# A change to a kernel

A Trainium2 kernel in raw Bass. Each change is traced through the code before it is run; then its result is given, and at the end why.

## The inputs

The reference program's inputs, by name, type and shape:

~~~text
x: float32 [16, 64, 256]
ctx_2048: float32 [16, 64, 256]
mask_BxS2_bk0: bool [16, 64]
L0_attn_Wq: float32 [256, 256]
L0_attn_Wk: float32 [256, 256]
L0_attn_Wv: float32 [256, 256]
L0_attn_Wo: float32 [256, 256]
L0_ffn_w_router: float32 [8, 256]
L0_ffn_wg: float32 [8, 640, 256]
L0_ffn_wu: float32 [8, 640, 256]
L0_ffn_wd: float32 [8, 256, 640]
L0_ffn_sg: float32 [2, 640, 256]
L0_ffn_su: float32 [2, 640, 256]
L0_ffn_sd: float32 [2, 256, 640]
L1_attn_Wq: float32 [256, 256]
L1_attn_Wk: float32 [256, 64]
L1_attn_Wv: float32 [256, 64]
L1_attn_Wo: float32 [256, 256]
L1_attn_lam: float32 [16]
L1_ffn_router_w: float32 [16, 256]
L1_ffn_expert_bias: float32 [16]
L1_ffn_gate_proj: float32 [16, 256, 224]
L1_ffn_up_proj: float32 [16, 256, 224]
L1_ffn_down_proj: float32 [16, 224, 256]
~~~

## The kernel

This version passes the check below. Parts that the changes do not touch are left out, as marked.

~~~python
from contextlib import ExitStack
import numpy as np
import concourse.bass as bass
from concourse import mybir
F32 = mybir.dt.float32
F32R = mybir.dt.float32r
BF16 = mybir.dt.bfloat16
U8 = mybir.dt.uint8
ALU = mybir.AluOpType
ACT = mybir.ActivationFunctionType
AX = mybir.AxisListType.X
P = 128
BATCH, SEQ, D = 16, 64, 256
TOKENS = BATCH * SEQ
TILES = TOKENS // P
C = D // P
B2 = P // SEQ
HEADS, HD = 16, 16
PAIRS = HEADS // 2
CH = HEADS // C
KV = 4
JP = 2
# ... lines 23 to 26 left out
SB, G4 = 4, 4
E0, SHARED0, I0, TOP0 = 8, 2, 640, 2
# ... lines 29 to 31 left out
BLOCKS0 = (TOKENS * TOP0 - E0) // P + E0
# ... lines 33 to 42 left out
K_ID, K_COS, K_SIN0, K_SIN1, K_H16, K_B8, K_CAUSAL, K_TRI0, K_TRI1, K_ONE4, K_COS1, K_TOK, K_REG, K_PAD = (
    0, 128, 144, 160, 176, 184, 192, 256, 320, 576, 580, 596, 604, 620)
K_ALL = 621
R_BLK, R_UP, R_ALL = 0, 48, 176
# ... lines 47 to 53 left out
class Steps:
    def __init__(self, eng, sem, per_round):
        self.eng, self.sem, self.per_round = eng, sem, per_round
    def start(self, i, n=0):
        self.base, self.n = i * self.per_round, n
    def done(self, ins):
        ins.then_inc(self.sem, 1)
        self.n += 1
    def wait(self):
        self.eng.wait_ge(self.sem, self.base + self.n)
    def end(self):
        assert self.n == self.per_round, (self.n, self.per_round)
def bc(ap, axis, n):
    ap = ap.unsqueeze(axis)
    shape = list(ap.shape)
    shape[axis] = n
    return ap.broadcast_to(shape)
def decoder_kernel(nc, x, consts, routing, w_attn0, ctx_rows, ctx_cols, ctx_lhs, mask, w_shared0, w_routed0, w_attn1, lam, bias1, w_ffn1,
                   out, ctx_dram, rows0_dram, y0_dram, rows1_dram, y1_dram):
    with ExitStack() as whole:
        X = whole.enter_context(nc.sbuf_tensor("X", [P, TILES, D], F32))
# ... lines 75 to 95 stand in the diff
    other = bc(scores[:, :, :], 2, E)
    own = bc(scores[:, :, :], 3, E)
    c4 = cmp[:, :].rearrange("p (t e f) -> p t e f", t=TILES, e=E)
    q4 = eq[:, :].rearrange("p (t e f) -> p t e f", t=TILES, e=E)
    nc.vector.tensor_tensor(c4, other, own, ALU.is_gt)
    step.done(nc.vector.tensor_tensor(q4, other, own, ALU.is_equal))
# ... lines 102 to 122 left out
def place_tokens(nc, dve, step, KR, tri, n_experts, top, n_blocks, sel, comb, prefix, count, more, nb, base, wide, dst, m, low,
                 destf, dest, wk, ebf, eb):
    E = n_experts
# ... lines 126 to 139 left out
    step.done(nc.vector.scalar_tensor_tensor(out=dst[:, :, :], in0=bc(base[:, :], 1, TILES), scalar=float(P), in1=prefix,
                                             op0=ALU.mult, op1=ALU.add))
    step.wait()
    nc.vector.scalar_tensor_tensor(out=m[:, :, :], in0=sel, scalar=-FAR, in1=dst[:, :, :], op0=ALU.mult, op1=ALU.add)
    after = wide[:, 0:n_blocks * E].rearrange("p (b e) -> p b e", e=E)
# ... lines 145 to 158 left out
        step.done(nc.vector.scalar_tensor_tensor(out=m[:, :, :], in0=hit[:, :, :], scalar=2 * FAR, in1=m[:, :, :],
                                                 op0=ALU.mult, op1=ALU.add))
# ... lines 161 to 168 left out
def attention0(nc, x, consts, routing, w_attn, ctx_rows, ctx_cols, mask, X, XN, xh, xl, K, KR, ps, dest, wk, eb, rows_dram,
# ... lines 170 to 172 left out
    with ctx:
        def sb(name, shape, dt=F32):
            return ctx.enter_context(nc.sbuf_tensor("a_" + name, shape, dt))
        def slots(name, shape, dt=F32):
            return [sb(f"{name}{s}", shape, dt) for s in range(2)]
        def sem(name):
            semaphores.append(nc.alloc_semaphore("a_" + name))
            return semaphores[-1]
        W = sb("W", [P, C, A_ALL])
        idb = sb("idb", [P, P], BF16)
        causal = sb("causal", [P, SEQ], BF16)
# ... lines 184 to 196 left out
        upper = sb("upper", [P, P], BF16)
# ... lines 198 to 221 left out
        Vbd = slots("Vbd", [P, B2, PAIRS, 2 * HD])
# ... lines 223 to 235 left out
        loaded = sem("loaded")
        ctx_loaded = [sem(f"ctx_loaded{s}") for s in range(2)]
        set_up = sem("set_up")
        bufs_set = sem("bufs_set")
# ... lines 240 to 288 left out
        ident = K[:, K_ID:K_ID + P]
        PAIRS_OF_TILES = TILES // 2
# ... lines 291 to 325 left out
        def _(pool):
# ... lines 327 to 342 left out
            for i in range(PAIRS_OF_TILES + 1):
                own, last = i < PAIRS_OF_TILES, i > 0
# ... lines 345 to 357 left out
        def _(dve):
# ... lines 359 to 444 left out
            for i in range(PAIRS_OF_TILES + 1):
                own, last = i < PAIRS_OF_TILES, i > 0
# ... lines 447 to 512 left out
        def _(act):
            def keep_xT(i, s, k):
                act.wait_ge(xn_turned[k], i * 2 + s + 1)
                at = (bank(s, 0)[:, 0:D], side(s)[:, 0:D], side(s)[:, D:2 * D])[k]
                to = xT[s] if k == 0 else xT1[s]
                nc.scalar.copy(to[:], at.rearrange("p (c t) -> p c t", c=C)).then_inc(xT_ready[k], 1)
            def place_v(i, s):
                act.wait_ge(v_ready, i * 2 + s + 1)
                for h in range(2):
                    at = slice(h * SEQ, (h + 1) * SEQ)
                    src = ps[at, 3 * s + 2, 0:B2 * P].rearrange("p (b n d) -> p b n d", b=B2, n=PAIRS)
                    ins = nc.scalar.copy(Vbd[s][at, :, :, h * HD:(h + 1) * HD], src)
# ... lines 525 to 552 left out
            for i in range(PAIRS_OF_TILES + 1):
                own, last = i < PAIRS_OF_TILES, i > 0
# ... lines 555 to 589 left out
        def _(pe):
            def turn_xn(i, s, k):
# ... lines 592 to 594 left out
                at = (bank(s, 0)[:, 0:D], side(s)[:, 0:D], side(s)[:, D:2 * D])[k]
# ... lines 596 to 613 left out
            def turn_qk(i, s):
                pe.wait_ge(rope_ready, i * 2 + s + 1)
                for n, (at_bank, done) in enumerate([(0, qT_turned), (1, kT_turned)]):
                    for c in range(C):
                        at = n * D + c * P
# ... lines 619 to 662 left out
            def x_turn_probs(i, s):
                pe.wait_ge(x_probs_ready, i * 2 + s + 1)
                nc.tensor.transpose(side(s)[:, D + P:2 * D], xp[s][:], ident).then_inc(x_pT_turned, 1)
# ... lines 666 to 674 left out
            pe.wait_ge(loaded, 16 * (4 + B2))
            pe.wait_ge(set_up, 1)
            for i in range(PAIRS_OF_TILES + 1):
                own, last = i < PAIRS_OF_TILES, i > 0
# ... lines 679 to 711 left out
                for s in range(2):
                    if own:
                        project_out(i, s)
            pe.wait_ge(chosen_ready, 1)
            nc.tensor.matmul(ps[:, 0, 0:TILES * E0], upper[:], chosen[:], start=True, stop=False, skip_group_check=True)
# ... lines 717 to 719 left out
            for t in range(TILES):
# ... lines 721 to 727 stand in the diff
    LEAD, LAG = 2, 2
    W_SLOTS, H_SLOTS = 4, 4
    GU = 2 * C * P
    WC = GU + D
    R_SLOTS, X_SLOTS = 3, 6
    PARTS = [(0, 256), (256, 256), (512, 128)]
    PER = len(PARTS)
    RU = BLOCKS0 * PER
# ... lines 736 to 741 stand in the diff
        def sem(name):
            semaphores.append(nc.alloc_semaphore(f"{tag}_{name}"))
            return semaphores[-1]
# ... lines 745 to 753 left out
        rw = [sb(f"rw{n}", [P, RW]) for n in range(R_SLOTS)]
        xs = [sb(f"xs{n}", [P, D]) for n in range(X_SLOTS)]
        xT = [sb(f"xT{n}", [P, C, P]) for n in range(2)]
        gate = [sb(f"gate{n}", [P, 256]) for n in range(2)]
# ... lines 758 to 764 stand in the diff
        wl_ready = sem("wl_ready")
# ... lines 766 to 785 left out
        h_kept = sem("h_kept")
# ... lines 787 to 794 stand in the diff
        @block.sync
        def _(sp):
            for j in range(SHARED_CHUNKS):
                if j >= W_SLOTS:
# ... lines 799 to 804 stand in the diff
                    sp.wait_ge(r_down, PER * (b - R_SLOTS + 1))
                sp.dma_start(rw[b % R_SLOTS][:], w_routed[expert]).then_inc(rw_loaded[b % R_SLOTS], 16)
            def load_rows(b):
                if b >= X_SLOTS:
                    sp.wait_ge(x_turned, b - X_SLOTS + 1)
                sp.dma_start(xs[b % X_SLOTS][:], rows_dram[b * P:(b + 1) * P]).then_inc(xs_loaded[b % X_SLOTS], 16)
            def store_block(b):
                sp.wait_ge(y_kept, b + 1)
                sp.dma_start(y_dram[b * P:(b + 1) * P], ys[b % 2][:]).then_inc(y_stored[b % 2], 16)
            for b in range(R_SLOTS):
                load_weights(b)
            sp.wait_ge(scattered, 16 * TILES * TOP0)
            for b in range(X_SLOTS):
                load_rows(b)
            for b in range(BLOCKS0):
                if b + X_SLOTS < BLOCKS0:
                    load_rows(b + X_SLOTS)
# ... lines 822 to 841 stand in the diff
                act.wait_ge(w_loaded[j % W_SLOTS], 16 * (j // W_SLOTS + 1))
                if j >= W_SLOTS:
                    act.wait_ge(down_done, (j - W_SLOTS + 1) * HALVES)
                nc.scalar.copy(wh[j % W_SLOTS][:], raw[j % W_SLOTS][:]).then_inc(wh_ready, 1)
            def high_h(u):
# ... lines 847 to 849 left out
                nc.scalar.copy(hh[u % H_SLOTS][:], h[u % H_SLOTS][:]).then_inc(hh_ready, 1)
# ... lines 851 to 863 left out
            for t in range(HALVES):
                nc.scalar.copy(oT[0][t][:], acc[0][t]).then_inc(oT_act, 1)
            def keep_hT(u):
                n = PARTS[u % PER][1]
                act.wait_ge(h_turned, u + 1)
# ... lines 869 to 875 stand in the diff
                    act.wait_ge(r_h, u - 1)
# ... lines 877 to 882 left out
        def _(dve):
            def split(j):
                dve.wait_ge(wh_ready, j + 1)
                nc.vector.tensor_tensor(wl[j % W_SLOTS][:], raw[j % W_SLOTS][:], wh[j % W_SLOTS][:].bitcast(F32),
                                        ALU.subtract).then_inc(wl_ready, 1)
            def low_h(u):
                dve.wait_ge(hh_ready, u + 1)
                nc.vector.tensor_tensor(hl[u % H_SLOTS][:], h[u % H_SLOTS][:], hh[u % H_SLOTS][:].bitcast(F32),
                                        ALU.subtract).then_inc(hl_ready, 1)
# ... lines 892 to 908 left out
            def keep_x(b):
                dve.wait_ge(x_turned, b + 1)
                if b >= 2:
                    dve.wait_ge(r_scored, (b - 1) * PER)
                nc.vector.tensor_copy(xT[b % 2][:].rearrange("p c t -> p (c t)"), ps[:, 6, 0:D]).then_inc(x_kept, 1)
            def keep_y(b):
                dve.wait_ge(r_down, PER * (b + 1))
# ... lines 916 to 923 stand in the diff
                    dve.wait_ge(h_turned, u - 1)
                nc.vector.tensor_tensor(rh[u % 2][:, 0:n], gate[u % 2][:, 0:n], ps[:, u % 4, n:2 * n], ALU.mult).then_inc(r_h, 1)
                if i == 0 and b + 1 < BLOCKS0:
                    keep_x(b + 1)
                if u >= D_LAG and (u - D_LAG) % PER == PER - 1:
                    keep_y((u - D_LAG) // PER)
            keep_y(BLOCKS0 - 1)
# ... lines 931 to 943 stand in the diff
                nc.tensor.matmul(dst, hi, rhs_hi, start=first, stop=False, **kw)
                nc.tensor.matmul(dst, hi, rhs_lo, start=False, stop=False, **kw)
                return nc.tensor.matmul(dst, lo, rhs_hi, start=False, stop=last, **kw)
            def gate_up(u):
                j, t = u // HALVES, u % HALVES
                w = j % W_SLOTS
                tok = slice(t * HT, (t + 1) * HT)
# ... lines 951 to 955 left out
                for n, done in ((0, gate_ready), (1, up_ready)):
                    for c in range(C):
                        at = slice((n * C + c) * P, (n * C + c + 1) * P)
# ... lines 959 to 961 left out
            def down(u):
# ... lines 963 to 966 left out
                for c in range(C):
                    at = slice(GU + c * P, GU + (c + 1) * P)
# ... lines 969 to 992 left out
            def routed_gate_up(u):
                b, i = u // PER, u % PER
                at, n = PARTS[i]
# ... lines 996 to 1013 left out
            def routed_down(u):
                b, i = u // PER, u % PER
                at, n = PARTS[i]
# ... lines 1017 to 1040 left out
            for t in range(TILES):
                if t >= 4:
                    pe.wait_ge(x_added, t - 3)
                else:
                    pe.wait_ge(r_h, RU)
                for c in range(C):
                    part = oT[c][t // 4][:, (t % 4) * P:(t % 4 + 1) * P]
# ... lines 1048 to 1054 stand in the diff
    BLK = 2 * KV
    SC = (HD // 2) ** -0.5
    XSC = 8.0 ** -0.5
    QROWS, KROWS = 96, 96 + G4
# ... lines 1059 to 1061 left out
    SU = SB * C * 2
# ... lines 1063 to 1067 left out
    VS = 32
    assert sorted(M_TURN + G_TURN) == list(range(TURNS))
    with ctx:
        def sb(name, shape, dt=F32):
            return ctx.enter_context(nc.sbuf_tensor("b_" + name, shape, dt))
        def slots(name, shape, dt=F32):
            return [sb(f"{name}{s}", shape, dt) for s in range(2)]
        def sem(name):
            semaphores.append(nc.alloc_semaphore("b_" + name))
            return semaphores[-1]
        W = sb("W", [P, C, W_ALL])
        idb = sb("idb", [P, P], BF16)
        sel = sb("sel", [P, SB, 2, 3, 32], F32R)
        causal = sb("causal", [P, SEQ], BF16)
# ... lines 1082 to 1098 left out
        dest = slots("dest", [P, TOP1], mybir.dt.int32)
        row = slots("row", [P, ROW1])
        chosen = sb("chosen", [P, TILES * E1], BF16)
        upper = sb("upper", [P, P], BF16)
# ... lines 1103 to 1110 left out
        after = sb("after", [P, MORE1, E1])
# ... lines 1112 to 1130 left out
        Vbd = slots("Vbd", [P, B2, 2, 2 * HD])
# ... lines 1132 to 1134 left out
        w = slots("w", [P, UNITS, KV])
        d = slots("d", [P, UNITS, KV, SEQ])
# ... lines 1137 to 1145 stand in the diff
        vraw = slots("vraw", [P, C, GT * 8])
        VT = slots("VT", [P, C * SB, G4, VS])
        PX = [sb(f"PX{n}", [P, C, D]) for n in range(RING)]
        ret = sb("ret", [P, 2, D])
# ... lines 1150 to 1158 stand in the diff
        rstd_ready = [sem(f"rstd_ready{k}") for k in range(3)]
        xn_ready = [sem(f"xn_ready{k}") for k in range(3)]
# ... lines 1161 to 1164 left out
        x_added = sem("x_added")
# ... lines 1166 to 1184 left out
        pT_ready = [sem(f"pT_ready{h}") for h in range(2)]
        pv_ready = sem("pv_ready")
# ... lines 1187 to 1196 stand in the diff
        q_spread = sem("q_spread")
        q_ready = sem("q_ready")
# ... lines 1199 to 1214 left out
        ones_set = sem("ones_set")
# ... lines 1216 to 1222 left out
        ident = K[:, K_ID:K_ID + P]
# ... lines 1224 to 1227 left out
        def _(sp):
            sp.dma_start(W[:], w_attn).then_inc(loaded, 16)
            sp.dma_start(biast[:], bc(bias, 0, P)).then_inc(loaded, 16)
            for jj in range(2):
                sp.dma_start(lamt[jj * SEQ:(jj + 1) * SEQ], bc(lam[jj], 0, SEQ)).then_inc(loaded, 16)
            def load_v(t, s):
                sp.dma_start(vraw[s][:], ctx_lhs[t]).then_inc(ctx_loaded[s], 16)
            def place_ctx(t, s):
                for n, part in enumerate((0, 1, 0)):
                    for g in range(G4):
# ... lines 1238 to 1253 stand in the diff
                    sp.wait_ge(vt_ready, i * 2 + s - 1)
                    load_v(i * 2 + s, s)
                    sp.wait_ge(ret_ready, i * 2 + s - 1)
                    place_ctx(i * 2 + s, s)
            for n in range(W_SLOTS1):
                sp.dma_start(rw[n][:], w_ffn[n]).then_inc(w_loaded[n], 16)
# ... lines 1260 to 1262 left out
        def _(pool):
            step = Steps(pool, pool_step, 0)
# ... lines 1265 to 1280 stand in the diff
                n = 2 if k == 2 else t % 2
                pool.wait_ge(var_ready[k], t + 1)
# ... lines 1283 to 1294 left out
            def differences(t, b):
# ... lines 1296 to 1303 left out
                nc.gpsimd.tensor_tensor(d[s][:, u].rearrange("p u g k -> p (u g) k"), e4[:, :, 0], e4[:, :, 1],
                                        ALU.subtract).then_inc(diff_ready, 1)
# ... lines 1306 to 1321 left out
            def scatter(t):
# ... lines 1323 to 1326 left out
                for k in range(TOP1):
                    pool.indirect_dma_start(rows_dram.rearrange("b p d -> (b p) d"),
                                            bass.IndirectOffsetOnAxis(ap=dest[t % 2][:, k:k + 1], axis=0), row[t % 2][:], None
                                            ).then_inc(scattered[t % 2], 16)
            for n in SPAN:
                e_, a_, b_, c_ = tiles(n)
                differences(a_, 1)
# ... lines 1334 to 1344 stand in the diff
                differences(e_, 0)
            scatter(TILES - 1)
        @block.vector
        def _(dve):
# ... lines 1349 to 1377 stand in the diff
                step.done(nc.vector.bn_aggr(mv[n][:], stats[n][:]))
                step.wait()
# ... lines 1380 to 1385 stand in the diff
                    return
                s = t % 2
                dve.wait_ge(qk_ready, t + 1)
                src = ps[:, 1, 0:320]
                nc.vector.tensor_tensor(qk[s][:].rearrange("p (h d) -> p h d", d=HD), src.rearrange("p (h d) -> p h d", d=HD),
                                        bc(K[:, K_COS1:K_COS1 + HD], 1, HEADS + KV), ALU.mult)
                q4 = src.rearrange("p (h e d) -> p h e d", e=2, d=HD // 2)
                sin = bc(K[:, K_SIN1:K_SIN1 + HD], 1, HEADS + KV).rearrange("p h (e d) -> p h e d", e=2)
# ... lines 1394 to 1401 left out
            def shift(t, k):
# ... lines 1403 to 1411 left out
                nc.vector.tensor_tensor(eu, sc, bc(m, 2, SEQ), ALU.subtract).then_inc(shifted, 1)
# ... lines 1413 to 1438 left out
            def add_attention(t):
# ... lines 1440 to 1442 left out
                nc.vector.tensor_tensor(X[:, t, :], ps[:, 1, 0:D], X[:, t, :], ALU.add).then_inc(x_added, 1)
                dve.wait_ge(x_added, t + 1)
                normalise(X[:, t, :], t % 2, 1)
            def query_rows(t):
# ... lines 1447 to 1450 left out
                nc.vector.tensor_scalar(xq[:], X[:, t, :], mv[s][:, 0:1], rstd[s][:], ALU.subtract, ALU.mult).then_inc(xn_ready[1], 1)
            def query_low(t):
# ... lines 1453 to 1456 left out
                nc.vector.tensor_tensor(xq_lo[:], xq[:], xq_hi[:].bitcast(F32), ALU.subtract).then_inc(xq_low, 1)
# ... lines 1458 to 1487 left out
            def take_logits(t):
# ... lines 1489 to 1493 left out
                if 0 < t < TILES - 1:
                    dve.wait_ge(prefixed, t)
                    nc.vector.tensor_tensor(slot_at[1 - s][:], ps[:, OUT, D:D + E1], K[:, K_REG:K_REG + E1], ALU.add).then_inc(slots_read, 1)
# ... lines 1497 to 1533 left out
            def assign_blocks():
# ... lines 1535 to 1560 left out
                nc.vector.tensor_copy(eb[:], ebf[:])
                b_steps.done(nc.vector.tensor_tensor(rbf[:], rbf[:], KR[:, R_BLK + 1:R_BLK + 1 + MORE1], ALU.add))
                b_steps.wait()
                nc.vector.tensor_scalar(rb[:], rbf[:], float(SPARE1), None, ALU.min)
                nc.vector.tensor_tensor(own[:, FIXED1:BLOCKS1], bc(ebf[:], 2, E1), bc(iota, 1, MORE1), ALU.is_equal)
                b_steps.end()
# ... lines 1567 to 1573 stand in the diff
                add_cross(c_)
# ... lines 1575 to 1580 stand in the diff
                query_low(a_)
                place_k(e_)
                maxima(b_, 6)
                expert_probs(c_)
                shift(e_, 0)
                shift(e_, 1)
                maxima(b_, 7)
                shift(e_, 2)
                shift(e_, 3)
# ... lines 1590 to 1595 stand in the diff
                pick(c_)
            take_slots(TILES - 1)
            assign_blocks()
        @block.scalar
        def _(act):
            def apply_norm(t, k):
# ... lines 1602 to 1608 left out
                nc.scalar.activation(to, X[:, t, :], ACT.Identity, bias=shift_by[n][:], scale=rstd[n][:]).then_inc(xn_ready[k], 1)
            def keep_xT(t, k):
# ... lines 1611 to 1614 left out
                nc.scalar.copy(to[:], ps[:, bank, 0:D].rearrange("p (c t) -> p c t", c=C)).then_inc(xT_ready[k], 1)
            def place_v(t):
# ... lines 1617 to 1622 stand in the diff
                    ins = nc.scalar.copy(Vbd[t % 2][at, :, :, h * HD:(h + 1) * HD], src)
                ins.then_inc(v_placed, 1)
            def keep_qT(t):
# ... lines 1626 to 1628 left out
                nc.scalar.copy(qT[t % 2][:].rearrange("p j h q -> p (j h q)"), ps[:, 0, 0:D]).then_inc(qT_ready, 1)
            def exps(t, b):
# ... lines 1631 to 1633 left out
                eb = e[t % 2][:, b * JP:(b + 1) * JP].rearrange("p u g h k -> p (u g h k)")
                nc.scalar.activation(eb, eb, ACT.Exp, scale=SC).then_inc(exp_ready, 1)
# ... lines 1636 to 1641 left out
            def keep_pT(t, h):
# ... lines 1643 to 1645 left out
                nc.scalar.copy(PT[t % 2][:, 2 * h:2 * h + 2].rearrange("p u g q -> p (u g q)"), ps[:, 1 - h, :]).then_inc(pT_ready[h], 1)
            def keep_aT(t):
# ... lines 1648 to 1650 left out
                nc.scalar.copy(aT[t % 2][:], ps[:, 2, 0:D].rearrange("p (c t) -> p c t", c=C)).then_inc(aT_ready, 1)
            def copy_v(t):
                if t is None:
# ... lines 1654 to 1659 stand in the diff
                vr = vraw[s][:].rearrange("p c (b h j d) -> p (c b) h j d", b=SB // 2, h=2, j=G4)
                for h in range(2):
                    ins = nc.scalar.copy(vt[:, :, h, :, 16 * h:16 * h + 8], vr[:, :, h])
                ins.then_inc(vt_ready, 1)
            def query_high(t):
# ... lines 1665 to 1667 left out
                nc.scalar.copy(xq_hi[:], xq[:]).then_inc(xq_high, 1)
            def keep_q(t):
# ... lines 1670 to 1672 left out
                nc.scalar.copy(Q[t % 2][0:QROWS].rearrange("p b m -> p (b m)"),
                               ps[0:QROWS, FIRST:FIRST + 2, :].rearrange("p u n -> p (u n)")).then_inc(q_ready, 1)
            def keep_max(t, b):
# ... lines 1676 to 1678 left out
                nc.scalar.copy(Q[t % 2][QROWS:KROWS, b], ps[QROWS:KROWS, RETS + M_TURN[b] % 2, 0:D]).then_inc(turn_read, 1)
# ... lines 1680 to 1687 left out
            def keep_ret(t):
# ... lines 1689 to 1691 left out
                nc.scalar.copy(ret[:], ps[:, OUT, :].rearrange("p (k m) -> p k m", k=2)).then_inc(ret_ready, 1)
            def exp_logits(t):
                if t is None:
                    return
# ... lines 1696 to 1704 stand in the diff
                keep_aT(a_)
                keep_max(b_, 1)
                x_exp(b_, 3)
                copy_v(a_)
# ... lines 1709 to 1714 stand in the diff
                keep_qT(e_)
                x_exp(b_, 5)
                x_exp(b_, 6)
                exp_logits(c_)
                keep_max(b_, 2)
# ... lines 1720 to 1723 left out
                exps(e_, 0)
# ... lines 1725 to 1742 left out
        def _(pe):
# ... lines 1744 to 1755 left out
            def project(t):
# ... lines 1757 to 1760 left out
                if t > 0:
                    pe.wait_ge(x_added, t)
# ... lines 1763 to 1776 left out
            def turn_qk(t):
# ... lines 1778 to 1787 left out
                for b in range(B2):
                    rows = slice(b * SEQ, (b + 1) * SEQ)
                    mm = nc.tensor.matmul(ps[rows, 1, 0:SEQ], qk[s][rows, D:D + SEQ], ident[rows, rows],
                                          start=True, stop=True, tile_position=(b * SEQ, b * SEQ))
                mm.then_inc(kT_turned, 1)
            def score(t, j):
                if t is None:
# ... lines 1795 to 1800 stand in the diff
                    pe.wait_ge(v_placed, t + 1)
                    pe.wait_ge(shifted, t * UNITS + 1)
                for b in range(B2):
                    bank = ps[:, (j * B2 + b) % 3, :]
                    nc.tensor.matmul(bank.rearrange("p (h k) -> p h k", k=SEQ), idb[:], bc(causal[:], 1, BLK),
                                     start=True, stop=False)
                for b in range(B2):
                    rows = slice(b * SEQ, (b + 1) * SEQ)
# ... lines 1809 to 1812 left out
            def turn_probs(t, b):
# ... lines 1814 to 1816 left out
                for n in range(4):
                    part = d[t % 2][:, b * JP + n // 2, 2 * (n % 2):2 * (n % 2) + 2].rearrange("p g k -> p (g k)")
# ... lines 1819 to 1840 left out
            def spread_q(t):
# ... lines 1842 to 1847 stand in the diff
                for b in range(SB):
                    at = slice(b % 2 * D, (b % 2 + 1) * D)
                    for n in range(2):
                        mm = nc.tensor.matmul(ps[0:QROWS, FIRST + b // 2, at], sel[:, b, n].rearrange("p n r -> p (n r)"),
# ... lines 1852 to 1875 left out
            def second_scores(t, g):
# ... lines 1877 to 1879 left out
                pe.wait_ge(turn_read, t * TURNS + (M_TURN[g // G4] + 1 if g % G4 == 0 else G_TURN[g] - 1))
# ... lines 1881 to 1886 left out
            def weigh_ctx(t, n):
# ... lines 1888 to 1896 left out
                for c in range(C):
                    for g in range(n * GROUP, (n + 1) * GROUP):
                        if c == 0:
                            pe.wait_ge(turn_read, t * TURNS + G_TURN[g] + 1)
                        block_of, j = g // G4, g % G4
                        r, at = 32 * j, block_of // 2 * D
                        mm = nc.tensor.matmul(ps[r:r + 32, OUT, at:at + D], VT[s][:, c * SB + block_of, j, :], PX[g % RING][:, c, :],
                                              start=(block_of % 2 == 0 and c == 0), stop=(block_of % 2 == 1 and c == C - 1),
                                              tile_position=(0, r))
                mm.then_inc(pvx_done, 1)
# ... lines 1907 to 1912 stand in the diff
                        mm = nc.tensor.matmul(ps[64 * k:64 * k + 64, OUT, q * D:(q + 1) * D], selr[:, q], ret[:, k],
                                              start=True, stop=True, tile_position=(0, 64 * k))
                mm.then_inc(ret_spread, 1)
            def count_in_front(t, at):
                pe.wait_ge(chosen_ready, t + 1)
                if t == 0:
                    pe.wait_ge(ones_set, 1)
# ... lines 1920 to 1922 left out
            def route(t):
# ... lines 1924 to 1928 left out
                for c in range(C):
                    mm = nc.tensor.matmul(ps[:, OUT, 0:E1], cT[:, c, :], W[:, c, W_R:W_R + E1],
# ... lines 1931 to 1937 stand in the diff
                score(a_, 0)
# ... lines 1939 to 1996 left out
def sparse_experts(nc, tag, w_dram, rows_dram, y_dram, X, K, KR, ps, rw, w_loaded, eb, rb, own, out):
    ctx = ExitStack()
    semaphores = list(w_loaded)
    W_SLOTS, X_SLOTS, Y_SLOTS, A_SLOTS = 2 * W_SLOTS1, 10, 4, 4
    GU, HID = 2 * I1, 2 * P
    DN = C * GU
    with ctx:
        def sb(name, shape, dt=F32):
            return ctx.enter_context(nc.sbuf_tensor(f"{tag}_{name}", shape, dt))
        def sem(name):
            semaphores.append(nc.alloc_semaphore(f"{tag}_{name}"))
            return semaphores[-1]
        rw = rw + [sb(f"rw{n}", [P, W1]) for n in range(W_SLOTS1, W_SLOTS)]
        w_loaded = w_loaded + [sem(f"w_loaded{n}") for n in range(W_SLOTS1, W_SLOTS)]
# ... lines 2011 to 2041 left out
        x_added = sem("x_added")
        stored = sem("stored")
        block = ctx.enter_context(nc.Block())
        ident = K[:, K_ID:K_ID + P]
        @block.sync
        def _(sp):
# ... lines 2048 to 2055 left out
            def load_rows(b):
                if b < FIXED1:
                    at = b * REGION1
                else:
                    at = sp.value_load(rb[0:1, b - FIXED1:b - FIXED1 + 1], min_val=0, max_val=SPARE1)
# ... lines 2061 to 2085 left out
        def _(pool):
            for n in range(2):
                ins = nc.gpsimd.memset(h[n][:, I1:HID], 0.0)
# ... lines 2089 to 2223 left out
    for at, n in ((K_TRI0, E0), (K_TRI1, E1)):
# ... lines 2225 to 2253 left out
        e, at, gu = len(gate), 0, []
# ... lines 2255 to 2265 left out
    w_attn1 = np.concatenate([wq1, a["L1_attn_Wk"], a["L1_attn_Wv"], wo1, a["L1_ffn_router_w"].T], axis=1)
# ... lines 2267 to 2295 left out
~~~

## The check

Each version is built for the chip and then run in the instruction-level simulator with its race detector on. The run must end, and the outputs must be finite and agree with the reference within bounds. A version can fail by a data race, a semaphore race, a deadlock, NaN or inf, wrong values, a read of memory that it has not written, or a refusal by the build. The simulator fills memory that was never written with NaN and refuses most reads of bytes that still belong to an earlier tile. The race detector takes semaphore waits and drains, with what follows from them, as order. Queue order serves between TensorE's matmuls and transposes, except in the row-tile case below; on another engine it does not order a compute instruction's write after an earlier compute instruction's read, whatever the distance. It also counts as data races, when nothing orders them, two engines on one PSUM bank and 32-partition quadrant, reads included; two matmuls from different row tiles of one tiling mode into one bank and quadrant; and two Pool instructions in which different Q7 cores both read or both write the same 16 partitions, the cores being counted from each operand's start partition. A wait on an engine's compute instruction covers its earlier compute instructions. Most reads of SBUF or PSUM bytes last written under another tensor's name are refused, padding included.

## Change 1, to the kernel above

~~~diff
--- before.py
+++ after.py
@@ -75,21 +75,23 @@
         K = whole.enter_context(nc.sbuf_tensor("K", [P, K_ALL], F32))
         KR = whole.enter_context(nc.sbuf_tensor("KR", [P, R_ALL], F32))
         ps = whole.enter_context(nc.psum_tensor("ps", [P, 8, 512], F32))
+        dest0 = whole.enter_context(nc.sbuf_tensor("dest0", [P, TOP0, TILES], mybir.dt.int32))
+        wk0 = whole.enter_context(nc.sbuf_tensor("wk0", [P, TOP0, TILES], F32))
         with nc.sbuf_tensor("XN", [P, TILES, D], F32) as XN, \
                 nc.sbuf_tensor("xh", [P, C, TOKENS], F32R) as xh, \
                 nc.sbuf_tensor("xl", [P, C, TOKENS], F32R) as xl, \
-                nc.sbuf_tensor("dest0", [P, TOP0, TILES], mybir.dt.int32) as dest0, \
-                nc.sbuf_tensor("wk0", [P, TOP0, TILES], F32) as wk0, \
                 nc.sbuf_tensor("eb0", [P, BLOCKS0], mybir.dt.int32) as eb0:
             attention0(nc, x, consts, routing, w_attn0, ctx_rows, ctx_cols, mask, X, XN, xh, xl, K, KR, ps, dest0, wk0, eb0, rows0_dram,
                        rows1_dram)
-            routed_experts(nc, "f0", w_shared0, w_routed0, rows0_dram, y0_dram, X, XN, xh, xl, K, ps, dest0, wk0, eb0)
+            routed_experts(nc, "f0", w_shared0, w_routed0, rows0_dram, y0_dram, X, XN, xh, xl, K, ps, dest0, eb0,
+                           ctx_rows, ctx_dram)
         eb1 = whole.enter_context(nc.sbuf_tensor("eb1", [P, MORE1], mybir.dt.int32))
         rb1 = whole.enter_context(nc.sbuf_tensor("rb1", [P, MORE1], mybir.dt.int32))
         own1 = whole.enter_context(nc.sbuf_tensor("own1", [P, BLOCKS1, E1], F32))
         rw1 = [whole.enter_context(nc.sbuf_tensor(f"rw1{n}", [P, W1], F32)) for n in range(W_SLOTS1)]
         w1_loaded = [nc.alloc_semaphore(f"w1_loaded{n}") for n in range(W_SLOTS1)]
-        attention1(nc, w_attn1, ctx_rows, ctx_lhs, lam, bias1, X, K, KR, ps, ctx_dram, rows1_dram, w_ffn1, rw1, w1_loaded, eb1, rb1, own1)
+        attention1(nc, w_attn1, ctx_lhs, lam, bias1, X, K, KR, ps, ctx_dram, y0_dram, dest0, wk0, rows1_dram, w_ffn1, rw1, w1_loaded, eb1, rb1,
+                   own1)
         sparse_experts(nc, "f1", w_ffn1, rows1_dram, y1_dram, X, K, KR, ps, rw1, w1_loaded, eb1, rb1, own1, out)
 def rank_and_combine(nc, dve, step, scores, tri, n_experts, top, cmp, eq, rank, sums, comb):
     E = n_experts
@@ -721,7 +723,8 @@
                 mm = nc.tensor.matmul(ps[:, 1, 0:E0], ones[:], chosen[:, t * E0:(t + 1) * E0], start=(t == 0), stop=(t == TILES - 1))
             mm.then_inc(counted, 1)
     end_program(nc, semaphores)
-def routed_experts(nc, tag, w_shared, w_routed, rows_dram, y_dram, X, XN, xh, xl, K, ps, dest, wk, eb):
+def routed_experts(nc, tag, w_shared, w_routed, rows_dram, y_dram, X, XN, xh, xl, K, ps, dest, eb,
+                   ctx_rows, ctx_dram):
     ctx = ExitStack()
     semaphores = []
     UNITS = HALVES * SHARED_CHUNKS
@@ -736,6 +739,7 @@
     RD = C * 2 * I0
     RW = RD + I0 // P * D
     T_LAG, D_LAG = 2, 3
+    CTX_AT, CTX_PARTS = 2, 4
     with ctx:
         def sb(name, shape, dt=F32):
             return ctx.enter_context(nc.sbuf_tensor(f"{tag}_{name}", shape, dt))
@@ -758,7 +762,8 @@
         rh = [sb(f"rh{n}", [P, 256]) for n in range(2)]
         rhT = [sb(f"rhT{n}", [P, 2, P]) for n in range(3)]
         ys = [sb(f"ys{n}", [P, D]) for n in range(2)]
-        yg = [[sb(f"yg{t}{k}", [P, D]) for k in range(TOP0)] for t in range(TILES)]
+        craw = sb("craw", [P, TILES, D])
+        chigh = sb("chigh", [P, TILES, D], F32R)
         w_loaded = [sem(f"w_loaded{n}") for n in range(W_SLOTS)]
         zeros_set = sem("zeros_set")
         wh_ready = sem("wh_ready")
@@ -787,8 +792,11 @@
         r_down = sem("r_down")
         y_kept = sem("y_kept")
         y_stored = [sem(f"y_stored{n}") for n in range(2)]
-        gathered = [sem(f"gathered{t}") for t in range(TILES)]
         x_added = sem("x_added")
+        craw_loaded = sem("craw_loaded")
+        ctx_high = sem("ctx_high")
+        ctx_low = sem("ctx_low")
+        ctx_stored = sem("ctx_stored")
         block = ctx.enter_context(nc.Block())
         ident = K[:, K_ID:K_ID + P]
         acc = [[ps[:, 4 + 2 * c + t, :] for t in range(HALVES)] for c in range(C)]
@@ -799,6 +807,7 @@
                     sp.wait_ge(wh_ready, j - W_SLOTS + 1)
                     sp.wait_ge(wl_ready, j - W_SLOTS + 1)
                 sp.dma_start(raw[j % W_SLOTS][:], w_shared[j]).then_inc(w_loaded[j % W_SLOTS], 16)
+            sp.dma_start(craw[:], ctx_rows.rearrange("t p d -> p t d")).then_inc(craw_loaded, 16)
             def load_weights(b):
                 expert = sp.value_load(eb[0:1, b:b + 1], min_val=0, max_val=E0 - 1)
                 if b >= R_SLOTS:
@@ -822,20 +831,20 @@
                 if b + R_SLOTS < BLOCKS0:
                     load_weights(b + R_SLOTS)
                 store_block(b)
+                if b == CTX_AT + CTX_PARTS:
+                    sp.wait_ge(ctx_high, CTX_PARTS)
+                    sp.dma_start(ctx_dram[0].rearrange("t p d -> p t d"), chigh[:].bitcast(F32)).then_inc(ctx_stored, 16)
+                    sp.wait_ge(ctx_low, CTX_PARTS)
+                    sp.dma_start(ctx_dram[1].rearrange("t p d -> p t d"), craw[:]).then_inc(ctx_stored, 16)
             for n in range(2):
                 sp.wait_ge(y_stored[n], 16 * ((BLOCKS0 + 1 - n) // 2))
+            sp.wait_ge(ctx_stored, 32)
         @block.gpsimd
         def _(pool):
             for t in range(TILES):
                 for k in range(TOP0):
                     pool.indirect_dma_start(rows_dram, bass.IndirectOffsetOnAxis(ap=dest[:, k, t:t + 1], axis=0), XN[:, t, :], None
                                             ).then_inc(scattered, 16)
-            for n in range(2):
-                pool.wait_ge(y_stored[n], 16 * ((BLOCKS0 + 1 - n) // 2))
-            for t in range(TILES):
-                for k in range(TOP0):
-                    pool.indirect_dma_start(yg[t][k][:], None, y_dram, bass.IndirectOffsetOnAxis(ap=dest[:, k, t:t + 1], axis=0)
-                                            ).then_inc(gathered[t], 16)
         @block.scalar
         def _(act):
             def split(j):
@@ -869,7 +878,13 @@
                 if u >= 3:
                     act.wait_ge(r_down, u - 2)
                 nc.scalar.copy(rhT[u % 3][:].rearrange("p c t -> p (c t)")[:, 0:n], ps[:, 4 + u % 2, 0:n]).then_inc(h_kept, 1)
+            def high_ctx(n):
+                act.wait_ge(craw_loaded, 16)
+                part = slice(n * TILES // CTX_PARTS, (n + 1) * TILES // CTX_PARTS)
+                nc.scalar.copy(chigh[:, part], craw[:, part]).then_inc(ctx_high, 1)
             for u in range(RU):
+                if u % PER == 0 and CTX_AT <= u // PER < CTX_AT + CTX_PARTS:
+                    high_ctx(u // PER - CTX_AT)
                 n = PARTS[u % PER][1]
                 act.wait_ge(r_scored, u + 1)
                 if u >= 2:
@@ -916,8 +931,15 @@
                 if b >= 2:
                     dve.wait_ge(y_stored[b % 2], 16 * (b // 2))
                 nc.vector.tensor_copy(ys[b % 2][:], ps[:, 7, 0:D]).then_inc(y_kept, 1)
+            def low_ctx(n):
+                dve.wait_ge(ctx_high, n + 1)
+                part = slice(n * TILES // CTX_PARTS, (n + 1) * TILES // CTX_PARTS)
+                nc.vector.tensor_tensor(craw[:, part].bitcast(F32R), craw[:, part], chigh[:, part].bitcast(F32),
+                                        ALU.subtract).then_inc(ctx_low, 1)
             keep_x(0)
             for u in range(RU):
+                if u % PER == 1 and CTX_AT <= u // PER < CTX_AT + CTX_PARTS:
+                    low_ctx(u // PER - CTX_AT)
                 b, i, n = u // PER, u % PER, PARTS[u % PER][1]
                 dve.wait_ge(r_silu, u + 1)
                 if u >= 2:
@@ -931,13 +953,6 @@
             for t in range(TILES):
                 dve.wait_ge(turned, t + 1)
                 nc.vector.tensor_tensor(X[:, t, :], ps[:, t % 4, 0:D], X[:, t, :], ALU.add).then_inc(x_added, 1)
-            for k in range(TOP0):
-                for t in range(TILES):
-                    if k == 0:
-                        dve.wait_ge(gathered[t], 16 * TOP0)
-                    dve.wait_ge(x_added, k * TILES + t + 1)
-                    nc.vector.scalar_tensor_tensor(out=X[:, t, :], in0=yg[t][k][:], scalar=wk[:, k, t:t + 1], in1=X[:, t, :],
-                                                   op0=ALU.mult, op1=ALU.add).then_inc(x_added, 1)
         @block.tensor
         def _(pe):
             def three(dst, hi, lo, rhs_hi, rhs_lo, first, last, **kw):
@@ -1048,7 +1063,7 @@
                     mm = nc.tensor.transpose(ps[:, t % 4, c * P:(c + 1) * P], part, ident)
                 mm.then_inc(turned, 1)
     end_program(nc, semaphores)
-def attention1(nc, w_attn, ctx_rows, ctx_lhs, lam, bias, X, K, KR, ps, ctx_dram, rows_dram, w_ffn, rw, w_loaded, eb, rb, own):
+def attention1(nc, w_attn, ctx_lhs, lam, bias, X, K, KR, ps, ctx_dram, y_dram, y_dest, wk, rows_dram, w_ffn, rw, w_loaded, eb, rb, own):
     ctx = ExitStack()
     semaphores = []
     UNITS = B2 * JP
@@ -1137,9 +1152,7 @@
         dsum = slots("dsum", [P, UNITS * KV])
         PT = slots("PT", [P, UNITS, 2, P])
         aT = slots("aT", [P, C, P])
-        craw = sb("craw", [P, TILES, D])
-        chigh = sb("chigh", [P, TILES, D], F32R)
-        clow = sb("clow", [P, TILES, D], F32R)
+        yg = [[sb(f"yg{t}{k}", [P, D]) for k in range(TOP0)] for t in range(TILES)]
         Q = slots("Q", [KROWS, SB, D], F32R)
         Cx = slots("Cx", [KROWS, SB, G4, D], F32R)
         smax = slots("smax", [P, SB, C, G4])
@@ -1150,9 +1163,14 @@
         rden = sb("rden", [P, D])
         selr = sb("selr", [P, 2, 64])
         loaded = sem("loaded")
-        set_up = sem("set_up")
-        bufs_set = sem("bufs_set")
-        c1_cleared = sem("c1_cleared")
+        gathered = [sem(f"gathered{t}") for t in range(TILES)]
+        rows_added = sem("rows_added")
+        mask_set = sem("mask_set")
+        sel_set = sem("sel_set")
+        selr_set = sem("selr_set")
+        vbd_cleared = sem("vbd_cleared")
+        cx_cleared = sem("cx_cleared")
+        vt_ones = sem("vt_ones")
         dve_step = sem("dve_step")
         pool_step = sem("pool_step")
         var_ready = [sem(f"var_ready{k}") for k in range(3)]
@@ -1187,10 +1205,6 @@
         aT_ready = sem("aT_ready")
         attn_ready = sem("attn_ready")
         ctx_loaded = [sem(f"ctx_loaded{s}") for s in range(2)]
-        ctx_high = sem("ctx_high")
-        ctx_low = sem("ctx_low")
-        ctx_stored = sem("ctx_stored")
-        craw_loaded = sem("craw_loaded")
         ctx_placed = [sem(f"ctx_placed{s}") for s in range(2)]
         vt_cleared = sem("vt_cleared")
         vt_ready = sem("vt_ready")
@@ -1238,16 +1252,10 @@
                         rows = slice(32 * n + 8 * g, 32 * n + 8 * g + 8)
                         src = ctx_dram[part, t].rearrange("(b g r) n -> g r b n", b=SB, g=G4)[g]
                         sp.dma_start(Cx[s][rows, :, g, :].bitcast(F32), src).then_inc(ctx_placed[s], 16)
-            sp.dma_start(craw[:], ctx_rows.rearrange("t p d -> p t d")).then_inc(craw_loaded, 16)
             for s in range(2):
                 load_v(s, s)
-            sp.wait_ge(ctx_high, 1)
-            sp.dma_start(ctx_dram[0].rearrange("t p d -> p t d"), chigh[:].bitcast(F32)).then_inc(ctx_stored, 16)
-            sp.wait_ge(ctx_low, 1)
-            sp.dma_start(ctx_dram[1].rearrange("t p d -> p t d"), clow[:].bitcast(F32)).then_inc(ctx_stored, 16)
-            sp.wait_ge(ctx_stored, 32)
-            sp.wait_ge(bufs_set, 3)
             for s in range(2):
+                sp.wait_ge(cx_cleared, s + 1)
                 place_ctx(s, s)
             for i in range(1, TILES // 2):
                 for s in range(2):
@@ -1265,16 +1273,23 @@
             step.start(0)
             nc.gpsimd.memset(half[:], -0.5)
             nc.gpsimd.memset(ones[:], 1.0).then_inc(ones_set, 1)
-            for s in range(2):
-                nc.gpsimd.memset(Vbd[s][:], 0.0)
+            def gather(t):
+                for k in range(TOP0):
+                    pool.indirect_dma_start(yg[t][k][:], None, y_dram, bass.IndirectOffsetOnAxis(ap=y_dest[:, k, t:t + 1], axis=0)
+                                            ).then_inc(gathered[t], 16)
+            def set_values(s):
                 nc.gpsimd.memset(VT[s][:], 0.0).then_inc(vt_cleared, 1)
                 pool.wait_ge(vt_cleared, s + 1)
                 for b in range(SB):
                     at = 16 * (b % 2) + 8
                     for c in range(C):
-                        nc.gpsimd.memset(VT[s][:, c * SB + b, :, at:at + 8], 1.0)
-            nc.gpsimd.memset(Cx[0][:].bitcast(F32), 0.0).then_inc(bufs_set, 1)
-            pool.wait_ge(bufs_set, 1)
+                        ins = nc.gpsimd.memset(VT[s][:, c * SB + b, :, at:at + 8], 1.0)
+                ins.then_inc(vt_ones, 1)
+            gather(0)
+            for s in range(2):
+                ins = nc.gpsimd.memset(Vbd[s][:], 0.0)
+            ins.then_inc(vbd_cleared, 1)
+            gather(1)
             def rsqrt(t, k):
                 if t is None:
                     return
@@ -1334,11 +1349,23 @@
                 normalise_diff(a_, 0)
                 normalise_diff(a_, 1)
                 rsqrt(e_, 0)
+                if e_ == 0:
+                    gather(2)
+                    set_values(0)
+                if e_ == 1:
+                    gather(4)
+                    gather(5)
                 if c_ == TILES - 1:
                     scatter(TILES - 2)
                 rsqrt(c_, 2)
                 rsqrt(a_, 1)
                 add_rope(e_)
+                if e_ == 0:
+                    gather(3)
+                    set_values(1)
+                if e_ == 1:
+                    gather(6)
+                    gather(7)
                 rank_experts(c_)
                 if c_ is not None:
                     scatter(c_ - 1 if c_ < TILES - 1 else None)
@@ -1349,29 +1376,31 @@
             step = Steps(dve, dve_step, 0)
             step.start(0)
             b_steps = Steps(dve, block_step, B_STEPS)
-            nc.vector.memset(Cx[1][:].bitcast(F32), 0.0).then_inc(c1_cleared, 1)
-            nc.vector.tensor_copy(idb[:], ident).then_inc(set_up, 1)
-            nc.vector.tensor_copy(upper[:], KR[:, R_UP:R_UP + P])
-            nc.vector.tensor_copy(causal[:], K[:, K_CAUSAL:K_CAUSAL + SEQ]).then_inc(set_up, 1)
-            eye = ident.rearrange("p (b r) -> p b r", b=SB)
-            nc.vector.tensor_copy(sel[:, :, 0, 0:2], bc(eye, 2, 2))
-            nc.vector.tensor_scalar(sel[:, :, 0, 2], eye, 0.0, None, ALU.mult)
-            nc.vector.tensor_scalar(sel[:, :, 1, 0:2], bc(eye, 2, 2), 0.0, None, ALU.mult)
-            nc.vector.tensor_copy(sel[:, :, 1, 2], eye).then_inc(set_up, 1)
-            for q in range(2):
-                ins = nc.vector.tensor_copy(selr[:, q].rearrange("p (h j r) -> p h j r", h=2, j=G4),
-                                            ident.rearrange("p (j h q r) -> p q h j r", j=G4, h=2, q=2)[:, q])
-            ins.then_inc(set_up, 1)
-            dve.wait_ge(bufs_set, 1)
-            dve.wait_ge(c1_cleared, 1)
-            for s in range(2):
-                for b in range(SB):
-                    one = K[QROWS:KROWS, K_ONE4:K_ONE4 + G4]
-                    ins = nc.vector.tensor_copy(Cx[s][QROWS:KROWS, b], bc(one, 2, D))
-                ins.then_inc(bufs_set, 1)
-            dve.wait_ge(loaded, 64)
-            dve.wait_ge(ctx_high, 1)
-            nc.vector.tensor_tensor(clow[:], craw[:], chigh[:].bitcast(F32), ALU.subtract).then_inc(ctx_low, 1)
+            def set_masks():
+                nc.vector.tensor_copy(idb[:], ident)
+                nc.vector.tensor_copy(causal[:], K[:, K_CAUSAL:K_CAUSAL + SEQ]).then_inc(mask_set, 1)
+            def set_selectors():
+                eye = ident.rearrange("p (b r) -> p b r", b=SB)
+                nc.vector.tensor_copy(sel[:, :, 0, 0:2], bc(eye, 2, 2))
+                nc.vector.tensor_scalar(sel[:, :, 0, 2], eye, 0.0, None, ALU.mult)
+                nc.vector.tensor_scalar(sel[:, :, 1, 0:2], bc(eye, 2, 2), 0.0, None, ALU.mult)
+                nc.vector.tensor_copy(sel[:, :, 1, 2], eye).then_inc(sel_set, 1)
+                nc.vector.tensor_copy(upper[:], KR[:, R_UP:R_UP + P])
+                for q in range(2):
+                    ins = nc.vector.tensor_copy(selr[:, q].rearrange("p (h j r) -> p h j r", h=2, j=G4),
+                                                ident.rearrange("p (j h q r) -> p q h j r", j=G4, h=2, q=2)[:, q])
+                ins.then_inc(selr_set, 1)
+            def clear_ctx(s):
+                nc.vector.memset(Cx[s][:].bitcast(F32), 0.0).then_inc(cx_cleared, 1)
+            def add_rows(t):
+                dve.wait_ge(gathered[t], 16 * TOP0)
+                for k in range(TOP0):
+                    ins = nc.vector.scalar_tensor_tensor(out=X[:, t, :], in0=yg[t][k][:], scalar=wk[:, k, t:t + 1], in1=X[:, t, :],
+                                                         op0=ALU.mult, op1=ALU.add)
+                    if k < TOP0 - 1:
+                        step.done(ins)
+                        step.wait()
+                ins.then_inc(rows_added, 1)
             def normalise(x, n, k):
                 step.done(nc.vector.bn_stats(stats[n][:], x))
                 step.wait()
@@ -1380,6 +1409,7 @@
                 nc.vector.tensor_scalar(veps[n][:], mv[n][:, 1:2], EPS, None, ALU.add).then_inc(var_ready[k], 1)
             def take(t):
                 if t is not None:
+                    dve.wait_ge(rows_added, t + 1)
                     normalise(X[:, t, :], t % 2, 0)
             def rope(t):
                 if t is None:
@@ -1567,7 +1597,13 @@
             for n in SPAN:
                 e_, a_, b_, c_ = tiles(n)
                 diff_sums(a_, 1)
+                if e_ == 0:
+                    set_masks()
+                    clear_ctx(0)
+                    add_rows(0)
                 take(e_)
+                if e_ == 0:
+                    set_selectors()
                 if c_ == TILES - 1:
                     take_slots(TILES - 2)
                 maxima(b_, 3)
@@ -1575,6 +1611,9 @@
                 add_attention(a_)
                 maxima(b_, 4)
                 rope(e_)
+                if e_ == 1:
+                    add_rows(2)
+                    add_rows(3)
                 query_rows(a_)
                 maxima(b_, 5)
                 take_logits(c_)
@@ -1590,6 +1629,12 @@
                 weights(e_, 0)
                 maxima(a_, 0)
                 weights(e_, 1)
+                if e_ == 0:
+                    clear_ctx(1)
+                    add_rows(1)
+                if e_ == 1:
+                    for t in range(4, TILES):
+                        add_rows(t)
                 maxima(a_, 1)
                 diff_sums(e_, 0)
                 maxima(a_, 2)
@@ -1617,6 +1662,8 @@
                 if t is None:
                     return
                 act.wait_ge(v_ready, t + 1)
+                if t == 0:
+                    act.wait_ge(vbd_cleared, 1)
                 for h in range(2):
                     at = slice(h * SEQ, (h + 1) * SEQ)
                     src = ps[at, 2, 0:B2 * 2 * HD].rearrange("p (b g d) -> p b g d", b=B2, g=2)
@@ -1654,6 +1701,8 @@
                     return
                 s = t % 2
                 act.wait_ge(ctx_loaded[s], (t // 2 + 1) * 16)
+                if t < 2:
+                    act.wait_ge(vt_ones, t + 1)
                 if t >= 2:
                     act.wait_ge(pvx_done, (t - 1) * GROUPS)
                 vt = VT[s][:].rearrange("p (k h) j x -> p k h j x", h=2)
@@ -1696,9 +1745,11 @@
                 s = t % 2
                 act.wait_ge(l_max, t + 1)
                 nc.scalar.activation(lexp[s][:], lg[s][:], ACT.Exp, bias=lmax[s][:], accum_out=lsum[s][:]).then_inc(l_exp, 1)
-            act.wait_ge(craw_loaded, 16)
-            nc.scalar.copy(chigh[:], craw[:]).then_inc(ctx_high, 1)
-            act.wait_ge(bufs_set, 3)
+            def set_max_rows(s):
+                act.wait_ge(cx_cleared, s + 1)
+                for b in range(SB):
+                    one = K[QROWS:KROWS, K_ONE4:K_ONE4 + G4]
+                    nc.scalar.copy(Cx[s][QROWS:KROWS, b], bc(one, 2, D))
             for n in SPAN:
                 e_, a_, b_, c_ = tiles(n)
                 apply_norm(e_, 0)
@@ -1709,6 +1760,8 @@
                 keep_xT(e_, 0)
                 apply_norm(c_, 2)
                 place_v(e_)
+                if e_ in (0, 1):
+                    set_max_rows(e_)
                 keep_xT(c_, 2)
                 query_high(a_)
                 x_exp(b_, 4)
@@ -1795,6 +1848,8 @@
                     return
                 s = t % 2
                 if j == 0:
+                    if t == 0:
+                        pe.wait_ge(mask_set, 1)
                     pe.wait_ge(qT_ready, t + 1)
                     pe.wait_ge(k_placed, t + 1)
                 else:
@@ -1842,6 +1897,8 @@
                 if t is None:
                     return
                 s = t % 2
+                if t == 0:
+                    pe.wait_ge(sel_set, 1)
                 pe.wait_ge(xq_low, t + 1)
                 if t > 0:
                     pe.wait_ge(s_max, t * SU // 2)
@@ -1907,6 +1964,8 @@
             def spread_ret(t):
                 if t is None:
                     return
+                if t == 0:
+                    pe.wait_ge(selr_set, 1)
                 pe.wait_ge(ret_ready, t + 1)
                 for q in range(2):
                     for k in range(2):
@@ -1931,7 +1990,6 @@
                                           start=(c == 0), stop=(c == C - 1))
                 mm.then_inc(logits_ready, 1)
             pe.wait_ge(loaded, 64)
-            pe.wait_ge(set_up, 4)
             for n in SPAN:
                 e_, a_, b_, c_ = tiles(n)
                 turn_max(c_, 2)
~~~

### Trace

1. The diff, hunk by hunk.
- decoder_kernel: `dest0` and `wk0` move to the outer stack. The calls change arguments.
- routed_experts buffers and semaphores: the `yg` grid leaves, `craw` and `chigh` enter. `gathered` leaves; `craw_loaded`, `ctx_high`, `ctx_low` and `ctx_stored` enter.
- routed_experts sync: one load of `craw`, two stores to `ctx_dram` after block 6, a last wait on `ctx_stored`.
- routed_experts Pool: the y gathers and their waits on `y_stored` leave.
- routed_experts scalar and vector: `high_ctx` and `low_ctx` in blocks 2 to 5. The weighted adds to `X` leave.
- attention1 buffers: `craw`, `chigh`, `clow` leave, `yg` enters. `set_up`, `bufs_set`, `c1_cleared` are replaced by finer semaphores.
- attention1 sync: `place_ctx` waits on `cx_cleared`.
- attention1 Pool: gathers spread over rounds 0 and 1, `set_values`, `vbd_cleared`.
- attention1 vector: `set_masks`, `set_selectors`, `clear_ctx`, `add_rows`; the `loaded` wait leaves.
- attention1 scalar: `set_max_rows`, and waits in `place_v` and `copy_v`.
- attention1 tensor: waits on `mask_set`, `sel_set`, `selr_set`.

2. Space. In routed_experts `yg` was 16 x 1024 = 16384 bytes per partition; `craw` plus `chigh` is 8192 + 8192 = 16384. In attention1 24576 bytes leave and 16384 enter. The two small tensors `dest0` and `wk0`, 64 bytes each before padding, now live on. The peak there falls by about 8 KiB. Semaphores in attention1: 15 enter, 7 leave, net 8 more. The total is in left-out lines.

3. Context split. Are the parts right? `part = slice(n * TILES // CTX_PARTS, ...)` gives 0:2, 2:4, 4:6, 6:8 for n = 0..3. The scalar engine runs n = u // 3 - 2 at u = 6, 9, 12, 15; vector runs it at u = 7, 10, 13, 16. `act.wait_ge(craw_loaded, 16)` covers the load, and `dve.wait_ge(ctx_high, n + 1)` puts the in-place write of part n after the scalar read of part n. Scalar may read part n+1 meanwhile, which is disjoint. The vector read of `craw` is ordered behind the load through `ctx_high`.

4. Legality of that write: `craw[:, part].bitcast(F32R)` is a 4-byte SBUF output with equal shape, and input and output are exactly the same elements, so no shifted overlap arises. Both stores are float32 to float32: `chigh[:].bitcast(F32)` and `craw[:]`, so no cast on the sync queue.

5. Can sync block for ever at b = 6? BLOCKS0 = 2040 // 128 + 8 = 23, so b = 6 occurs. `store_block(6)` already waits for `y_kept` 7, which vector reaches after u = 20 or later, past the fourth `low_ctx` at u = 16 and so past the fourth `high_ctx`. Both counts are 4. `sp.wait_ge(ctx_stored, 32)` is the full sum of two DMAs, so the data have landed before the program ends.

6. y rows. Pool used to wait on `y_stored` before gathering. Now `gather(0)` has no wait of its own. Sync still waits for 16*12 on slot 0 and 16*11 on slot 1 before it leaves the block, and the gather is in the next program after `end_program`. `X`, `rows_dram` and `eb` cross a program boundary in the same manner. That boundary closes it; its body is not printed.

7. Gather and add, tile by tile. `gathered[t]` receives 2 x 16 = 32 and `add_rows(t)` waits 16 * TOP0 = 32, one semaphore per tile. Round 0: vector adds tile 0 before `take(0)`, tile 1 late in the round. Round 1: `take(1)` needs `rows_added` 2, present; then tiles 2 and 3, then 4 to 7. `take(2)` needs 3, `take(7)` needs 8, which stands after round 1. The first add has `step.done` and `step.wait`, so the second reads a finished `X[:, t]`. `step` counts from one running n, so the extra step shifts nothing.

8. Deadlock in these. Pool issues gathers 0 and 1 before its first `rsqrt`, gathers 2 and 3 in round 0, 4 and 5 after `rsqrt(1)`, 6 and 7 after `add_rope(1)`. Vector needs 0 at once, 1 late in round 0, 2 and 3 after `rope(1)`, 4 to 7 after `weights(1, 1)`. `add_rope(1)` depends on `rope(1)`, which is issued before them. No cycle.

9. `Cx`. `clear_ctx(0)` gives `cx_cleared` 1, `clear_ctx(1)` gives 2. Sync waits s + 1 and writes rows 0..95; scalar waits s + 1 and writes rows 96..99. The rows are disjoint. `set_max_rows` has no increment: what orders TensorE's read of rows 96..99? `second_scores` waits on `turn_read`, which `keep_max` on the scalar queue raises after the max rows of that slot (slot 0 in round 0, slot 1 in round 1, both before their tile's `keep_max`). A wait on that later scalar instruction covers the earlier ones. Scalar does `set_max_rows(1)` in round 1, and `cx_cleared` 2 comes in vector's round 0, so it cannot stick.

10. `VT` and `Vbd`. `set_values(s)` zeroes, waits `vt_cleared` s + 1, writes the ones, raises `vt_ones`. `copy_v` for t < 2 waits t + 1. The `Vbd` memsets cover both slots before `vbd_cleared` 1, and `place_v(0)` waits; `place_v(1)` follows on the same queue after that wait.

11. Constants. `set_masks` raises `mask_set` after `causal`, covering `idb`; `score(0, 0)` waits. `spread_q(0)` waits `sel_set`. `upper` has no increment, but precedes `selr` on vector, so `selr_set` covers it; `spread_ret(0)` comes before tile 0 reaches the router, where `count_in_front` reads it.

12. Removed `dve.wait_ge(loaded, 64)`: `biast` and `lamt` must be loaded before use. TensorE waits `loaded` 64 first, and `rope(0)` on vector waits `qk_ready`, which follows. Uses of weights, logits and ret come after it, so they inherit that order.

13. Removed `pool.wait_ge(bufs_set, 1)`: it also covered `nc.gpsimd.memset(half[:], -0.5)` for a later Pool read. Does `rsqrt(0)` read `half` unordered? Its body is left out. Between them lie the `ones` memset, two gathers and two large `Vbd` memsets, and `rsqrt` waits `var_ready`, which waits on `gathered[0]`, raised by a DMA that Pool issued after the memset. Each core also reads only partitions that it wrote itself if both operands start at 0. The Trainium skill asks for a wait only where a different core wrote the bytes. Whether the detector carries order through the gather is not visible, so a residual risk stays open.

14. Weighing. No printed line gives a certain fault. The riskiest new access with a printed closure is TensorE reading the scalar-written rows of `Cx`, closed by `pe.wait_ge(turn_read, ...)`. The largest open doubt is `half` in step 13, which would show as a data race. The forecast is a pass.

Verdict before the run: it passes the check (chance of passing: 75 in 100).

### Result

The version failed with a data race.

~~~text
RaceCondition: Single-core race (core 0)
READ(b_half) without proper synchronization with prior op WRITE(b_half) which is Pool instruction #61, but this READ is only synchronized with Pool instructions through #60.
Prior Instruction I-4604 :  PL Memset out=[dt.float32@b_half_set:[[1, 128], [1, 1]]] mode=Const constant=3204448256 
Current Instruction I-4621 :  PL TensorTensor wait:S[b_var_ready0]>=1 out=[dt.float32@b_rstd0_set:[[1, 128], [1, 1]]] in=[dt.float32@b_veps0_set:[[1, 128], [1, 1]], dt.float32@b_half_set:[[1, 128], [1, 1]]] op=AluOpType.pow  update:S[b_pool_step]++1
~~~

## Trying a fix

Step 13 found this: Pool #61 is the memset of `half` (I-4604), and I-4621 is the `pow` in `rsqrt` that reads it, ordered only through #60. The gather gave no order. A Pool wait on an increment after that memset is needed; `vbd_cleared` serves.

~~~diff
--- before.py
+++ after.py
@@ -1291,4 +1291,5 @@
             ins.then_inc(vbd_cleared, 1)
             gather(1)
+            pool.wait_ge(vbd_cleared, 1)
             def rsqrt(t, k):
                 if t is None:
~~~

The last `Vbd` memset follows the memset of `half` on Pool, so waiting for its increment covers `half` for every later Pool read. The one increment is issued before the wait, so it cannot deadlock, and no count or allocation changes. Every printed reader of the other split semaphores has a wait. A second fault in left-out bodies, such as an early reader of a constant once covered by `set_up`, is the remaining risk. Chance of passing: 85 in 100.

The patched version passed the check.

The pass confirms that a Pool wait behind the memset of `half` closes the race, and no other fault showed; the patched version was not run on a chip. The patch cures the fault for the check. It orders a little more than `half` needs, since Pool also waits for the `Vbd` clears. `pool.wait_ge(ones_set, 1)` in its place would be a narrower wait that covers `half`.

## Why change 1 failed

The rule that decides the case comes from the check: waits and drains count as order, while queue position on Pool does not order this read after the earlier write. A wait on a Pool compute instruction covers earlier Pool compute instructions; the wait reached through the gather's DMA completion did not.

Before the change, `pool.wait_ge(vt_cleared, s + 1)` and `pool.wait_ge(bufs_set, 1)` stood in the set-up and covered `half`. The change deleted the second and moved the first behind `rsqrt(e_, 0)`.

On a chip. Only the checker objects to this; by the code and the pages no harm to the result on a chip follows (not run).

The trace in hindsight. Step 13 found the place but left it as a residual risk, and step 14 named it the largest open doubt, yet forecast a pass. Step 13 leaned on intervening memsets, on the gather and on "Each core also reads only partitions that it wrote itself". Distance and core ownership are not orders under the stated check. The path through `gathered[0]` waits on a DMA, while the covering rule speaks of a wait on an engine's compute instruction.

The printed code allowed a firmer forecast: the memset of `half` has no increment, and the printed set-up no longer holds a Pool wait on a Pool memset before the loop. The read of `half` itself stands in left-out lines of `rsqrt`; the message shows it.

Step 13 also named only `bufs_set` as the lost cover. Step 10 walked `set_values` without noting that its `vt_cleared` wait had moved behind the first `rsqrt`.

To carry over. When set-up waits of an engine other than TensorE are deleted or moved, list every earlier write of that engine, with or without its own increment. Before its first reader on the same engine, find a drain or a wait that covers the write. The wait may be on the write's own increment or on that of a later compute instruction of the engine, directly or through another engine that waited for it. The completion of a DMA that the engine issued later is not such a cover.
